# A change to a kernel

A Trainium2 kernel in raw Bass. Each change is traced through the code before it is run; then its result is given, and at the end why.

## The inputs

The reference program's inputs, by name, type and shape:

~~~text
L0_attn_x: float32 [4, 512, 256]
L0_attn_wq: float32 [256, 256]
L0_attn_bq: float32 [256]
L0_attn_wk: float32 [256, 256]
L0_attn_bk: float32 [256]
L0_attn_wv: float32 [256, 256]
L0_attn_bv: float32 [256]
L0_attn_wg: float32 [256, 256]
L0_attn_bg: float32 [256]
L0_attn_wo: float32 [256, 256]
L0_attn_bo: float32 [256]
L0_attn_gn_w: float32 [256]
L0_attn_gn_b: float32 [256]
L0_attn_gamma: float32 [16]
L0_ffn_gate_kernel: float32 [256, 8]
L0_ffn_w0_kernel: float32 [8, 256, 512]
L0_ffn_w1_kernel: float32 [8, 256, 512]
L0_ffn_wo_kernel: float32 [8, 512, 256]
L0_c: float32 [4, 256]
L0_wmod: float32 [256, 1536]
~~~

## The kernel

This version passes the check below. Parts that the changes do not touch are left out, as marked.

~~~python
from contextlib import ExitStack
import concourse.bass as bass
from concourse import mybir
F32 = mybir.dt.float32
I32 = mybir.dt.int32
U32 = mybir.dt.uint32
ALU = mybir.AluOpType
ACT = mybir.ActivationFunctionType
AX = mybir.AxisListType
P = 128
B, S, D = 4, 512, 256
H, DH = 16, 16
FT = D // P
HPT = H // FT
NC = S // P
NTOK = B * S
E, F = 8, 512
KF = F // P
TOPK = 2
EPS = 1e-5
COMB, TOK, BAT, ROW = D, D + E, D + E + 1, D + E + 2
META = ROW - D
# ... lines 23 to 28 stand in the diff
TAIL = [("st0", "dve"), ("h2T0", "act"), ("h2T1", "act"), ("logits", "dve"), ("st1", "dve"), ("rank", "dve"),
        ("st2", "dve"), ("gn", "dve"), ("wo01", "dve"), ("wo23", "dve")]
LATER = ("h2T0", "h2T1", "logits", "rank")
CREDIT = 2
class Ring:
    def __init__(self, items, banks, full, drained, later=()):
        self.names = [n for n, _ in items]
        self.who = [w for _, w in items]
        self.banks, self.full, self.drained, self.later = banks, full, drained, later
    def round(self, b, name):
        return b + 1 if name in self.later else b
    def bank(self, name):
        return self.banks[self.names.index(name) % 2]
    def filled(self, b, name):
        return self.round(b, name) * len(self.names) + (self.names.index(name) + 1)
    def drains(self, b, name):
        return self.count(self.round(b, name), self.names.index(name))
# ... lines 46 to 54 left out
def adaln_block(nc, x, wq, bq, wk, bk, wv, bv, wg, bg, wo, bo, gn_w, gn_b, gamma,
                gate_k, w0, w1, wo_e, c, wmod, out):
    ctx = ExitStack()
    with ctx:
        def sb(name, shape, dt=F32):
            return ctx.enter_context(nc.sbuf_tensor(name, shape, dt))
# ... lines 61 to 63 left out
        routed = nc.dram_tensor("routed", [PAD_ROW + P, ROW], F32, kind="Internal").ap()
        gb_dram = nc.dram_tensor("gb_dram", [B, D], F32, kind="Internal").ap()
        gsc_dram = nc.dram_tensor("gsc_dram", [B, 3 * D], F32, kind="Internal").ap()
        xs = sb("xs", [P, B * NC, D])
        wq_s, wk_s, wv_s, wg_s, wo_s = (sb(n, [P, FT, D]) for n in ("wq_s", "wk_s", "wv_s", "wg_s", "wo_s"))
# ... lines 69 to 76 left out
        ident, tri, ones, blk, blkavg = (sb(n, [P, P]) for n in ("ident", "tri", "ones", "blk", "blkavg"))
# ... lines 78 to 80 left out
        ebase_i, ebase = sb("ebase_i", [P, E], I32), sb("ebase", [P, E])
        tokid = sb("tokid", [P, B * NC], I32)
        batid = sb("batid", [P, B * NC], I32)
        tmpl = sb("tmpl", [P, ROW])
        saT, ca1T = sb("saT", [P, FT, B]), sb("ca1T", [P, FT, B])
        gsc = sb("gsc", [P, B, 3 * D])
        dmask = sb("dmask", [P, H, P])
# ... lines 88 to 92 left out
        hT = sb("hT", [P, FT, S])
# ... lines 94 to 98 left out
        sm = sb("sm", [P, 4, 4 * P])
# ... lines 100 to 107 left out
        h2 = sb("h2", [P, NC, ROW])
        h2T = hT
# ... lines 110 to 118 left out
        carry = sb("carry", [P, NC + 1, E])
        pos, posk, posf = sb("pos", [P, NC, E]), sb("posk", [P, 2, NC, E]), sb("posf", [P, 2, NC])
        idx = sb("idx", [P, 2, NC], I32)
        cnt, cnti, tls, stc, enc, bas = (sb("cnt", [E, 1]), sb("cnti", [E, 1], I32), sb("tls", [E, 1]),
# ... lines 123 to 143 stand in the diff
        def sems(names):
            return [sem(n) for n in names.split()]
        c_in, wmod_in, small_in, w_in, wo_in, we_in, gsc_in = sems("c_in wmod_in small_in w_in wo_in we_in gsc_in")
        x_in = sems("x_in0 x_in1 x_in2 x_in3")
        const_zero, const_ready, tmpl_ready, dve_const = sems("const_zero const_ready tmpl_ready dve_const")
        setup_chain, ln1_chain, front_chain, tail_chain, table_chain = sems(
            "setup_chain ln1_chain front_chain tail_chain table_chain")
        tanh_c, silu_ready, setup_pe, modT_ready, modrow_ready, bgh_ready, setup_done = sems(
            "tanh_c silu_ready setup_pe modT_ready modrow_ready bgh_ready setup_done")
        gb_out, gsc_out, tmpl_out = sems("gb_out gsc_out tmpl_out")
        var1, rstd1, xn_ready, qd_ready, qx_pool, qx_act, z_ready = sems(
            "var1 rstd1 xn_ready qd_ready qx_pool qx_act z_ready")
# ... lines 156 to 166 stand in the diff
        added, added_ok, pool_passed, dve_passed = sems("added added_ok pool_passed dve_passed")
        SMALL, CONSTS = 16 * 10, 12
        N_FRONT_CHAIN, N_TAIL_CHAIN = 4, 45
        def row_loads(i, s):
            if isinstance(i, int):
                return i // 2 + 1
            return loop_loads[0] + s // 2 + 1
# ... lines 174 to 190 stand in the diff
        x_v = x.rearrange("b (t p) d -> b p t d", p=P)
        out_v = out[0:NTOK, :].rearrange("(b t p) d -> b p t d", p=P, t=NC)
        wk_v = lambda w: w.rearrange("(k p) n -> p k n", p=P)
        col = lambda v: v.rearrange("(k p) -> p k", p=P)
# ... lines 195 to 200 stand in the diff
            for s, v in pairs:
                eng.wait_ge(s, v)
            eng.sem_inc(passed, 1)
# ... lines 204 to 209 left out
        def _(sp):
# ... lines 211 to 233 left out
            sp.wait_ge(tmpl_ready, 1)
            sp.dma_start(routed[PAD_ROW:PAD_ROW + P, :], tmpl[:, :]).then_inc(tmpl_out, 16)
            sp.wait_ge(setup_pe, 3)
# ... lines 237 to 263 stand in the diff
        @block.gpsimd
        def _(pool):
            g = nc.gpsimd
            for t, value in ((ident[:, :], 0.0), (tri[:, :], 1.0), (blk[:, :], 1.0), (hmask[:, :], 1.0),
                             (tmpl[:, :], 0.0)):
                last = g.memset(t, value)
            last.then_inc(const_zero, 1)
# ... lines 271 to 302 left out
            def group_power(b):
                wait(pool, tail.drains(b, "gn"))
                power(grs[:, :], gve[:, :], FT, grstd)
            def modulate(b):
                pool.wait_ge(var2, b + 1)
                power(rs2[:, :], ve2[:, :], NC, rstd2)
                hv = h2[:, :, 0:D]
                pool.wait_ge(h2n_ready, NC * b + NC)
                g.tensor_tensor(hv, hv, gsc[:, bass.ds(b, 1), 2 * D:3 * D].broadcast_to([P, NC, D]),
                                ALU.mult).then_inc(h2m_ready, 1)
                pool.wait_ge(h2m_ready, b + 1)
                g.tensor_tensor(hv, hv, gsc[:, bass.ds(b, 1), D:2 * D].broadcast_to([P, NC, D]),
                                ALU.add).then_inc(h2_ready, 1)
            def scatter(b, tiles):
                if 0 in tiles:
                    settle(pool, [(idx_ready, b + 1), (row_ready, b + 1)], pool_passed)
                for t in tiles:
                    for k in range(TOPK):
                        g.indirect_dma_start(routed, bass.IndirectOffsetOnAxis(ap=idx[:, k, t:t + 1], axis=0),
                                             h2[:, t, :], None).then_inc(scattered, 16)
            def scatter_done(b):
                pool.wait_ge(scattered, 16 * (TOPK * NC) * b + 16 * (TOPK * NC))
                pool.sem_inc(h2_free, 1)
# ... lines 326 to 336 left out
            with pool.Fori(0, B - 1) as b:
# ... lines 338 to 341 left out
                expand_q(b + 1, 2)
                scatter(b, (0,))
# ... lines 344 to 360 stand in the diff
                settle(pool, [(y_done, i + 3)], pool_passed)
                g.indirect_dma_start(out, bass.IndirectOffsetOnAxis(
                    ap=meta[s % 4][:, TOK - D:TOK - D + 1].bitcast(I32), axis=0), ey[s % 2], None,
# ... lines 364 to 376 stand in the diff
            a = nc.scalar
            act.wait_ge(c_in, 16)
            a.activation(c_t, c_s, ACT.Tanh, scale=0.5).then_inc(tanh_c, 1)
# ... lines 380 to 406 left out
            def expand_q(b, c):
# ... lines 408 to 410 left out
                for h in range(HPT):
                    a.activation(qx[:, 1, h * P:(h + 1) * P], qT[:, 1, c * P:(c + 1) * P], ACT.Copy,
                                 scale=hmask[:, h:h + 1]).then_inc(qx_act, 1)
            def group_normed(b):
                act.wait_ge(gn_ab, b + 1)
                for ft in range(FT):
                    a.activation(ro[:, ft, :], ret[ft][:, :], ACT.Identity, scale=gA[:, ft:ft + 1],
                                 bias=gB[:, ft:ft + 1]).then_inc(ro_ready, 1)
# ... lines 419 to 425 stand in the diff
            act.sem_inc(tail.drained["act"], CREDIT + 2)
            act.sem_inc(front.drained["act"], CREDIT)
            act.sem_inc(ro_ready, 2)
# ... lines 429 to 438 left out
            with act.Fori(0, B - 1) as b:
# ... lines 440 to 448 left out
                h2_features(b)
                top_tanh(b)
# ... lines 451 to 459 stand in the diff
                act.wait_ge(dn_full, i + 1)
                a.copy(eit[s % 2], ps[5][:, :].rearrange("p (k n) -> p k n", k=KF)).then_inc(it_act, 1)
# ... lines 462 to 474 stand in the diff
            class Chain:
                def __init__(self, s, per):
# ... lines 477 to 479 left out
                def inc(self, ins):
                    ins.then_inc(self.s, 1)
                    self.k += 1
                def value(self):
                    return self.s, self.b * self.per + self.k
                def wait(self):
                    dve.wait_ge(*self.value())
                def link(self, ins):
                    self.inc(ins)
                    self.wait()
# ... lines 490 to 577 left out
            def gates_and_rows(b):
# ... lines 579 to 584 left out
                for n, t0 in (("v01", 0), ("v23", 2)):
                    dve.wait_ge(front.full, front.filled(b, n))
                    for t in range(2):
                        ins = v.tensor_tensor(heads(vx[:, t0 + t, :], H // 2),
# ... lines 589 to 601 left out
            def chunk_dve(b, c, between=None):
                if c < NC - 1:
# ... lines 604 to 611 left out
                    if c:
# ... lines 613 to 615 left out
                        for ft in range(FT):
                            v.scalar_tensor_tensor(out=state[:, ft, :], in0=state[:, ft, :],
                                                   scalar=qdec[:, ft, P:P + 1], in1=stt[:, ft, :],
                                                   op0=ALU.mult, op1=ALU.add).then_inc(state_up, 1)
                for g in range(4):
# ... lines 621 to 623 left out
                    v.tensor_tensor(sm[:, g, :], sc[n % 2][:, :],
                                    dmask[:, 4 * g:4 * g + 4, :].rearrange("p h n -> p (h n)"),
                                    ALU.mult).then_inc(masked, 1)
                    if g == 1 and between is not None:
                        between()
            def group_norm(b):
                tl.start(b)
                settle(dve, [(pv_done, grp(b, 4 * NC) + 4)], dve_passed)
                for ft in range(FT):
                    tl.inc(v.bn_stats(gst[:, ft, :], ret[ft][:, :]))
                settle(dve, [tl.value()], dve_passed)
                tl.inc(v.bn_aggr(gmv[:, 0, :], gst[:, 0, :]))
# ... lines 636 to 638 left out
                tl.link(v.tensor_copy(gav[:, :, :], gb_[:, 0:2 * FT].rearrange("p (k m) -> p k m", k=FT)))
                tl.link(v.tensor_tensor(gd[:, :], gmv[:, :, 0], gav[:, :, 0], ALU.subtract))
                v.tensor_tensor(gd2[:, :], gd[:, :], gd[:, :], ALU.mult).then_inc(gn_dev, 1)
                dve.wait_ge(tail.full, tail.filled(b, "gn"))
                v.scalar_tensor_tensor(out=gve[:, :], in0=gb_[:, 8:8 + FT], scalar=EPS, in1=gav[:, :, 1],
                                       op0=ALU.add, op1=ALU.add).then_inc(tail.drained["dve"], 1)
                dve.wait_ge(grstd, b + 1)
                tl.link(v.scalar_tensor_tensor(out=gA[:, :], in0=grs[:, :], scalar=0.5, in1=gnw_s[:, :],
# ... lines 647 to 658 stand in the diff
                    tl.link(v.tensor_tensor(att, att, bo_bc[:, :].unsqueeze(1).broadcast_to([P, 2, D]), ALU.add))
                    tl.link(v.tensor_tensor(att, att, gsc[:, bass.ds(b, 1), 0:D].broadcast_to([P, 2, D]), ALU.mult))
                    xv = xs[:, bass.ds(NC * b + t0, 2), :]
                    v.tensor_tensor(xv, xv, att, ALU.add).then_inc(tail.drained["dve"], 1)
                settle(dve, [tail.drains(b, "wo23")], dve_passed)
                norm_stats(tl, NC * b, NC, 0, st2, mv2, ve2, var2)
            def second_norm(b):
                dve.wait_ge(rstd2, b + 1)
                dve.wait_ge(h2_free, b + 1)
                for t in range(NC):
                    v.tensor_scalar(h2[:, t, 0:D], tile_of_x(NC * b + t), mv2[:, t, 0:1], rs2[:, t:t + 1],
                                    ALU.subtract, ALU.mult).then_inc(h2n_ready, 1)
            def choose(b):
                dve.wait_ge(tail.full, tail.filled(b, "logits"))
                v.tensor_copy(lg[:, :, :], tail.bank("logits")[:, 0:NC * E].rearrange("p (t e) -> p t e", e=E))\
# ... lines 674 to 723 left out
            dve.sem_inc(tail.drained["dve"], 1)
            dve.wait_ge(rstd1, 2)
            dve.wait_ge(gsc_in, 16)
            with dve.Fori(0, B - 1) as b:
                chunk_dve(b, 2)
# ... lines 729 to 734 stand in the diff
                chunk_dve(b + 1, 0)
# ... lines 736 to 779 stand in the diff
                dve.wait_ge(added_ok, i + 1)
# ... lines 781 to 799 stand in the diff
                const = isinstance(i, int)
                if not (const and not 0 <= i - 1 < N_TILES):
                    hidden(i - 1, s - 1)
                if not (const and not 0 <= i - 2 < N_TILES):
                    weighted(i - 2, s - 2)
                if not (const and not 0 <= i + 1 < N_TILES):
# ... lines 806 to 813 stand in the diff
            pe.wait_ge(silu_ready, 1)
            pe.wait_ge(const_ready, CONSTS)
            for k in range(FT):
                last = tr(ps[4][:, k * B:(k + 1) * B], c_t[:, k * P:(k + 1) * P], ident[0:B, 0:B])
            last.then_inc(setup_pe, 1)
            pe.wait_ge(silu_ready, 2)
            pe.wait_ge(wmod_in, 16)
            for m in range(2 * FT):
                for k in range(FT):
                    last = mm(ps[5][:, m * B:(m + 1) * B], wmod_s[:, k, m * P:(m + 1) * P], siluT[:, k, :],
# ... lines 824 to 850 left out
            def rows_v_k(b):
                for n, t0 in (("v01", 0), ("v23", 2)):
                    wait(pe, front.free(b, n))
                    for t in range(2):
                        for k in range(FT):
                            last = mm(front.bank(n)[:, t * D:(t + 1) * D], hT[:, k, (t0 + t) * P:(t0 + t + 1) * P],
                                      wv_s[:, k, :], start=k == 0, stop=k == FT - 1)
                    last.then_inc(front.full, 1)
                wait(pe, front.drains(b, "k1"))
                for n, c0, m in (("kd01", 0, 2), ("kd2", 2, 1)):
                    wait(pe, front.free(b, n))
                    for c in range(m):
                        for ft in range(FT):
                            last = tr(front.bank(n)[:, c * D + ft * P:c * D + (ft + 1) * P],
                                      kT[:, ft, (c0 + c) * P:(c0 + c + 1) * P], ident[:, :])
                    last.then_inc(front.full, 1)
            def chunk_pe(b, c):
                cs = slice(c * P, (c + 1) * P)
                if c == 0:
                    pe.wait_ge(ro_ready, 2 * b + 2)
                    pe.wait_ge(qd_ready, 2 * b + 2)
                    wait(pe, front.drains(b, "kd2"))
                else:
                    if c == 1:
                        wait(pe, tail.drains(b, "st0"))
                        if isinstance(b, int) and b == 0:
                            pe.sem_inc(tail.full, 3)
# ... lines 878 to 882 left out
                if c < NC - 1:
                    n = f"st{c}"
                    wait(pe, tail.free(b, n))
                    for ft in range(FT):
                        last = mm(tail.bank(n)[:, ft * P:(ft + 1) * P], kd[:, c, ft * P:(ft + 1) * P],
                                  heads(vx[:, c, ft * D:(ft + 1) * D], HPT // 2), start=True, stop=True)
                    last.then_inc(tail.full, 1)
                for g in range(4):
# ... lines 891 to 893 left out
                    elif g == 2:
                        pe.wait_ge(qx_act, NC * HPT * b + HPT * (c + 1))
                    pe.wait_ge(masked, grp(b, n) + 1)
                    mm(sc[n % 2][:, :], kT[:, ft, cs], qx[:, ft, (g % 2) * 512:(g % 2 + 1) * 512],
                       start=True, stop=True).then_inc(scored, 1)
                for g in range(4):
                    n, ft = 4 * c + g, g // 2
                    pe.wait_ge(masked, grp(b, n) + (1 + 2))
                    for i in range(4):
                        j, q = (4 * (g % 2) + i) // 2, i % 2
                        at = ft * D + j * 4 * DH + q * 2 * DH
                        last = mm(ret[ft][32 * j:32 * j + 32, cs], vx[:, c, at:at + 2 * DH],
                                  sm[:, g, i * P:(i + 1) * P], start=c == 0 and q == 0, stop=q == 1,
                                  skip_group_check=True)
                    last.then_inc(pv_done, 1)
            def average(b):
                pe.wait_ge(gn_stat, b + 1)
                wait(pe, tail.free(b, "gn"))
                mm(tail.bank("gn")[:, 0:2 * FT], blkavg[:, :], gmv[:, :, :].rearrange("p k m -> p (k m)"),
                   start=True, stop=True).then_inc(gn_full, 1)
            def average_dev(b):
                pe.wait_ge(gn_dev, b + 1)
                mm(tail.bank("gn")[:, 8:8 + FT], blkavg[:, :], gd2[:, :], start=True, stop=True)\
                    .then_inc(tail.full, 1)
            def out_rows(b):
                pe.wait_ge(prod_ready, 2 * b + 2)
                for n, t0 in (("wo01", 0), ("wo23", 2)):
                    wait(pe, tail.free(b, n))
                    for t in range(2):
                        for k in range(FT):
# ... lines 924 to 937 stand in the diff
                    for k in range(FT):
                        last = mm(tail.bank("logits")[:, t * E:(t + 1) * E], h2T[:, k, t * P:(t + 1) * P],
                                  gate_s[:, k, :], start=k == 0, stop=k == FT - 1)
                last.then_inc(tail.full, 1)
            def rank(b):
                wait(pe, tail.free(b, "rank"))
                pe.wait_ge(msk_ready, b + 1)
                mv = msk[:, :, :].rearrange("p t e -> p (t e)")
                mm(tail.bank("rank")[:, 0:NC * E], tri[:, :], mv, start=True, stop=True)
                mm(tail.bank("rank")[:, 64:64 + NC * E], ones[:, :], mv, start=True, stop=True).then_inc(tail.full, 1)
# ... lines 948 to 959 left out
            with pe.Fori(0, B - 1) as b:
# ... lines 961 to 964 left out
                wait(pe, front.drains(b + 1, "hT1"))
# ... lines 966 to 968 left out
                out_rows(b)
                project(b + 1, "k", wk_s, [1])
# ... lines 971 to 1007 stand in the diff
                    last = tr(ps[4][:, k * P:(k + 1) * P], rows[s % 2][:, k * P:(k + 1) * P], ident[:, :])
# ... lines 1009 to 1015 stand in the diff
                pe.wait_ge(in_done, 2 * i + 6)
                pe.wait_ge(it_act, i + 1)
                for k in range(KF):
# ... lines 1019 to 1050 stand in the diff
def kernel(**inputs):
    import numpy as _np
# ... lines 1053 to 1065 left out
~~~

## The check

Each version is built for the chip and then run in the instruction-level simulator with its race detector on. The run must end, and the outputs must be finite and agree with the reference within bounds. A version can fail by a data race, a semaphore race, a deadlock, NaN or inf, wrong values, a read of memory that it has not written, or a refusal by the build. The simulator fills memory that was never written with NaN and refuses most reads of bytes that still belong to an earlier tile.

## Change 1, to the kernel above

~~~diff
--- before.py
+++ after.py
@@ -23,6 +23,8 @@
 REGION = NTOK + P
 PAD_ROW = E * REGION
 N_TILES = (NTOK * TOPK + E * (P - 1)) // P
+EARLY = 10
+assert EARLY <= ((B - 1) * S * TOPK - E * (P - 1)) // P
 WE = FT * F * 2 + KF * D
 FRONT = [("hT0", "act"), ("hT1", "act"), ("q0", "act"), ("q1", "act"), ("k0", "act"), ("k1", "act"),
          ("g0", "act"), ("g1", "act"), ("v01", "dve"), ("v23", "dve"), ("kd01", "dve"), ("kd2", "dve")]
@@ -123,21 +125,25 @@
                                          sb("stc", [E, 1]), sb("enc", [E, 1]), sb("bas", [E, 1]))
         ecol_i, ecol, tile_i, tile_f = (sb("ecol_i", [E, 1], I32), sb("ecol", [E, 1]),
                                         sb("tile_i", [E, N_TILES], I32), sb("tile_f", [E, N_TILES]))
-        ge, ine, row0 = (z[0:E, 0, 64 * u:64 * u + N_TILES] for u in range(3))
-        tab = z[0:E, 1, 0:2 * N_TILES].rearrange("e (a n) -> e a n", a=2)
-        tabi = sb("tabi", [1, 2, N_TILES], I32)
+        ge, ine, row0 = (hT[0:E, 0, 64 * u:64 * u + N_TILES] for u in range(3))
+        tab = hT[0:E, 1, 0:2 * N_TILES].rearrange("e (a n) -> e a n", a=2)
+        tabi = [sb(f"tabi{u}", [1, 2, N_TILES], I32) for u in range(2)]
+        base0, tlf, done = sb("base0", [E, 1]), sb("tlf", [E, 1]), sb("done", [E, 1])
         padr, padi = sb("padr", [1, E]), sb("padi", [1, E], I32)
-        rows = [h2[:, 0, :], h2[:, 1, :]]
+        rows = [w[:, :, :].rearrange("p k n -> p (k n)")[:, 0:ROW] for w in (wq_s, wk_s)]
         rT = [xn[:, 2 * u, :].rearrange("p (k n) -> p k n", k=FT) for u in range(2)]
         eth = [sm[:, u, :] for u in range(2)]
-        ein = [sm[:, 2 + u, :] for u in range(2)]
+        ein = [dmask[:, 4 * u:4 * u + 4, :].rearrange("p h n -> p (h n)") for u in range(2)]
         eit = [qx[:, u, 0:F].rearrange("p (k n) -> p k n", k=KF) for u in range(2)]
-        ey = [hT[:, u, 0:D] for u in range(2)]
-        gbr = [hT[:, u, D:2 * D] for u in range(2)]
+        ey = [wg_s[:, u, :] for u in range(2)]
+        gbr = [wv_s[:, u, :] for u in range(2)]
         meta = [sb(f"meta{u}", [P, META]) for u in range(4)]
         ps = [ctx.enter_context(nc.psum_tensor(f"ps{i}", [P, 512], F32)) for i in range(8)]
         ret = [ps[0], ps[1]]
         sc = [ps[2], ps[3]]
+        up_ps = [[ps[2], ps[3]], [ps[0], ps[1]]]
+        down_ps = ps[6][:, 0:D]
+        table_ps = ps[7][:, D:2 * D]
         front = Ring(FRONT, [ps[4], ps[5]], sem("front_full"), {"act": sem("front_act"), "dve": sem("front_dve")})
         tail = Ring(TAIL, [ps[6], ps[7]], sem("tail_full"), {"act": sem("tail_act"), "dve": sem("tail_dve")},
                     LATER)
@@ -156,11 +162,12 @@
         scored, masked, pv_done, state_up = sems("scored masked pv_done state_up")
         gn_stat, gn_full, gn_dev, grstd, gn_ab, ro_ready, prod_ready = sems(
             "gn_stat gn_full gn_dev grstd gn_ab ro_ready prod_ready")
-        x2_out, var2, rstd2, h2n_ready, h2m_ready, h2_ready, row_ready = sems(
-            "x2_out var2 rstd2 h2n_ready h2m_ready h2_ready row_ready")
+        x2_out, x2_last, var2, rstd2, h2n_ready, h2m_ready, h2_ready, row_ready = sems(
+            "x2_out x2_last var2 rstd2 h2n_ready h2m_ready h2_ready row_ready")
         vd_ready, vt_ready, msk_ready, idx_ready, scattered, h2_free = sems(
             "vd_ready vt_ready msk_ready idx_ready scattered h2_free")
-        pad_ready, pad_out, tls_ready, table_pe, tab_ready = sems("pad_ready pad_out tls_ready table_pe tab_ready")
+        pad_ready, pad_early, pad_out, tls_ready, table_pe, tab_ready = sems(
+            "pad_ready pad_early pad_out tls_ready table_pe tab_ready")
         row_in, gbr_in = sems("row_in0 row_in1"), sems("gbr_in0 gbr_in1")
         rt_full, rt_dve, row_used, up0_full, up1_full, th_done, in_done, it_full, it_act, dn_full, y_done = sems(
             "rt_full rt_dve row_used up0_full up1_full th_done in_done it_full it_act dn_full y_done")
@@ -174,17 +181,20 @@
         def gbr_value(i, s):
             return gbr_in[s % 2], 16 * row_loads(i, s)
         loop_loads = [None]
-        def run_steps(eng, step):
-            lead = 2
-            loops = (N_TILES - 1 - lead) // 4
-            for i in range(lead):
+        def run_steps(eng, step, first=0):
+            loops = (N_TILES - 1 - EARLY) // 4
+            for i in range(first, EARLY):
                 step(i, i)
+            if eng is not nc.scalar:
+                eng.wait_ge(tab_ready, 4)
             with eng.Fori(0, loops) as j:
                 loop_loads[0] = 2 * j
-                for s in range(lead, lead + 4):
+                for s in range(EARLY, EARLY + 4):
                     step(4 * j + s, s)
-            for i in range(lead + 4 * loops, N_TILES + 2):
+            for i in range(EARLY + 4 * loops, N_TILES + 2):
                 step(i, i)
+        def table(i):
+            return tabi[0] if isinstance(i, int) and i < EARLY else tabi[1]
         def heads(ap, pairs):
             base = [list(d) for d in ap.ap]
             return bass.AP(ap.tensor, ap.offset, [base[0], [4 * DH, pairs], [3 * DH, 2], [1, DH]])
@@ -195,6 +205,8 @@
         wmod_v = wk_v(wmod)
         we_v = [(0, w0, FT, F), (FT * F, w1, FT, F), (2 * FT * F, wo_e, KF, D)]
         w0e = lambda e, k: we[:, e, k * F:(k + 1) * F]
+        def h2T_bank(b, ft):
+            return ps[7] if isinstance(b, int) and b == B - 1 else tail.bank(f"h2T{ft}")
         def wait(eng, pair):
             eng.wait_ge(pair[0], pair[1])
         def settle(eng, pairs, passed):
@@ -237,27 +249,38 @@
             sp.wait_ge(gb_out, 16)
             load_expert(E - 2)
             load_expert(E - 1)
-            with sp.Fori(0, B) as b:
+            def store_x(b, done_sem):
                 wait(sp, tail.drains(b, "wo23"))
                 sp.dma_start(out_v[bass.ds(b, 1)].rearrange("b p t d -> p (b t) d"),
-                             xs[:, bass.ds(b * NC, NC), :]).then_inc(x2_out, 16)
-            sp.wait_ge(pad_ready, 1)
-            for e in range(E):
-                r = sp.value_load(padi[0:1, e:e + 1], min_val=0, max_val=PAD_ROW - P)
-                sp.dma_start(routed[bass.ds(r, P), :], tmpl[:, :]).then_inc(pad_out, 16)
+                             xs[:, bass.ds(b * NC, NC), :]).then_inc(done_sem, 16)
+            with sp.Fori(0, B - 1) as b:
+                store_x(b, x2_out)
+            def load_rows(i, s):
+                r = sp.value_load(table(i)[0:1, 0, bass.ds(i, 1)], min_val=0, max_val=PAD_ROW)
+                sp.wait_ge(row_used, i + 1)
+                sp.dma_start(rows[s % 2], routed[bass.ds(r, P), :]).then_inc(row_in[s % 2], 16)
             sp.wait_ge(tab_ready, 2)
+            sp.wait_ge(h2_free, B)
+            for i in range(EARLY):
+                load_rows(i, i)
+                if i == 2:
+                    store_x(B - 1, x2_last)
+                if i == 7:
+                    sp.wait_ge(pad_ready, 1)
+                    for e in range(E):
+                        r = sp.value_load(padi[0:1, e:e + 1], min_val=0, max_val=PAD_ROW - P)
+                        sp.dma_start(routed[bass.ds(r, P), :], tmpl[:, :]).then_inc(pad_out, 16)
+            sp.wait_ge(tab_ready, 4)
             sp.wait_ge(tmpl_out, 16)
             sp.wait_ge(pad_out, 16 * E)
             sp.wait_ge(scattered, 16 * TOPK * NC * B)
-            def load_rows(i, s, n):
-                r = sp.value_load(tabi[0:1, 0, bass.ds(i, 1)], min_val=0, max_val=PAD_ROW)
-                sp.wait_ge(row_used, i + 1)
-                sp.dma_start(rows[s % 2], routed[bass.ds(r, P), :]).then_inc(row_in[s % 2], 16)
-            with sp.Fori(0, N_TILES // 4) as j:
-                for s in range(4):
-                    load_rows(4 * j + s, s, 2 * j + s // 2)
-            for i in range(N_TILES // 4 * 4, N_TILES):
-                load_rows(i, i, i // 2)
+            loads = (N_TILES - EARLY) // 4
+            with sp.Fori(0, loads) as j:
+                for s in range(EARLY, EARLY + 4):
+                    load_rows(4 * j + s, s)
+            for i in range(EARLY + 4 * loads, N_TILES):
+                load_rows(i, i)
+            sp.wait_ge(x2_last, 16)
             sp.wait_ge(x2_out, 16 * B)
             sp.wait_ge(gb_out, 16)
             sp.wait_ge(added, 16 * N_TILES)
@@ -344,17 +367,13 @@
                 expand_q(b + 1, 3)
                 scatter(b, (1, 2, 3))
                 scatter_done(b)
-            group_power(B - 1)
-            modulate(B - 1)
-            scatter(B - 1, range(NC))
-            scatter_done(B - 1)
-            def fetch_gb(i, s, n):
+            def fetch_gb(i, s):
                 settle(pool, [(row_used, i + 3), (y_done, i + 1)], pool_passed)
                 g.indirect_dma_start(gbr[s % 2], None, gb_dram, bass.IndirectOffsetOnAxis(
                     ap=meta[s % 4][:, BAT - D:BAT - D + 1].bitcast(I32), axis=0)).then_inc(gbr_in[s % 2], 16)
             def add_rows(i, s, first=False, last=False):
                 if not last:
-                    fetch_gb(i + 1, s + 1, None)
+                    fetch_gb(i + 1, s + 1)
                 if not first:
                     pool.wait_ge(added, 16 * i)
                     pool.sem_inc(added_ok, 1)
@@ -364,13 +383,22 @@
                     compute_op=ALU.add).then_inc(added, 16)
             pool.sem_inc(added_ok, 4)
             pool.wait_ge(gb_out, 16)
-            pool.wait_ge(x2_out, 16 * B)
-            fetch_gb(0, 0, None)
-            add_rows(0, 0, first=True)
-            with pool.Fori(0, (N_TILES - 3) // 4) as j:
-                for s in range(1, 5):
+            pool.wait_ge(x2_out, 16 * (B - 1))
+            group_power(B - 1)
+            fetch_gb(0, 0)
+            modulate(B - 1)
+            for i in range(EARLY):
+                add_rows(i, i, first=i == 0)
+                if i == 2:
+                    scatter(B - 1, (0, 1))
+                if i == 3:
+                    scatter(B - 1, (2, 3))
+            pool.wait_ge(x2_last, 16)
+            loops = (N_TILES - 1 - EARLY) // 4
+            with pool.Fori(0, loops) as j:
+                for s in range(EARLY, EARLY + 4):
                     add_rows(4 * j + s, s)
-            for i in range(N_TILES - 2, N_TILES):
+            for i in range(EARLY + 4 * loops, N_TILES):
                 add_rows(i, i, last=i == N_TILES - 1)
         @block.scalar
         def _(act):
@@ -419,7 +447,7 @@
             def h2_features(b):
                 for ft in range(FT):
                     act.wait_ge(tail.full, tail.filled(b, f"h2T{ft}"))
-                    a.copy(h2T[:, ft, :], tail.bank(f"h2T{ft}")[:, :]).then_inc(tail.drained["act"], 1)
+                    a.copy(h2T[:, ft, :], h2T_bank(b, ft)[:, :]).then_inc(tail.drained["act"], 1)
             def top_tanh(b):
                 act.wait_ge(vd_ready, b + 1)
                 a.activation(vt[:, :], vd[:, :], ACT.Tanh, scale=0.5).then_inc(vt_ready, 1)
@@ -451,9 +479,6 @@
             b = B - 1
             expand_q(b, 2)
             expand_q(b, 3)
-            group_normed(b)
-            h2_features(b)
-            top_tanh(b)
             act.sem_inc(it_act, 1)
             def turn_back(i, s):
                 act.wait_ge(it_full, i + 3)
@@ -462,13 +487,20 @@
             def tanh_part(i, s):
                 act.wait_ge(up0_full, i + 1)
                 act.wait_ge(in_done, 2 * i + 2)
-                a.activation(eth[s % 2], ps[2 * (s % 2)][:, :], ACT.Tanh, scale=0.5).then_inc(th_done, 1)
+                a.activation(eth[s % 2], up_ps[s % 2][0][:, :], ACT.Tanh, scale=0.5).then_inc(th_done, 1)
             def act_step(i, s):
                 if not (isinstance(i, int) and not 0 <= i - 1 < N_TILES):
                     turn_back(i - 1, s - 1)
                 if not (isinstance(i, int) and i >= N_TILES):
                     tanh_part(i, s)
-            run_steps(act, act_step)
+            group_normed(b)
+            for i in range(4):
+                act_step(i, i)
+                if i == 2:
+                    h2_features(b)
+                if i == 3:
+                    top_tanh(b)
+            run_steps(act, act_step, first=4)
         @block.vector
         def _(dve):
             v = nc.vector
@@ -647,12 +679,13 @@
                                                op0=ALU.mult, op1=ALU.mult))
                 tl.link(v.tensor_tensor(gt[:, :], gav[:, :, 0], gA[:, :], ALU.mult))
                 v.tensor_tensor(gB[:, :], gnb_s[:, :], gt[:, :], ALU.subtract).then_inc(gn_ab, 1)
-            def attention_out(b):
+            def gated(b):
                 for ft in range(FT):
                     dve.wait_ge(ro_ready, 2 * b + (2 + ft + 1))
                     v.tensor_tensor(ro[:, ft, :], ro[:, ft, :],
                                     z[:, ft, :],
                                     ALU.mult).then_inc(prod_ready, 1)
+            def attention_out(b):
                 for n, t0 in (("wo01", 0), ("wo23", 2)):
                     dve.wait_ge(tail.full, tail.filled(b, n))
                     att = tail.bank(n)[:, :].rearrange("p (t d) -> p t d", t=2)
@@ -729,6 +762,7 @@
                 chunk_dve(b, 3, between=lambda: normed(b + 1))
                 group_norm(b)
                 decay_q(b + 1)
+                gated(b)
                 attention_out(b)
                 gates_and_rows(b + 1)
                 second_norm(b)
@@ -736,44 +770,47 @@
                 choose(b)
                 chunk_dve(b + 1, 1)
                 places(b)
-            b = B - 1
-            chunk_dve(b, 2)
-            chunk_dve(b, 3)
-            group_norm(b)
-            attention_out(b)
-            dve.sem_inc(tail.drained["dve"], 1)
-            second_norm(b)
-            choose(b)
-            dve.sem_inc(tail.drained["dve"], 1)
-            places(b)
             tb.start(0)
-            tb.link(v.tensor_tensor(padr[:, :], carry[0:1, 0, :], ebase[0:1, :], ALU.add))
-            v.tensor_copy(padi[:, :], padr[:, :]).then_inc(pad_ready, 1)
-            tb.link(v.tensor_scalar(bas[:, :], ecol[:, :], float(REGION), float(-PAD_ROW), ALU.mult, ALU.add))
-            dve.wait_ge(table_pe, 1)
-            tb.link(v.tensor_scalar(cnti[:, :], ps[2][0:E, 0:1], float(P - 1), None, ALU.add))
-            tb.link(v.tensor_scalar(cnti[:, :], cnti[:, :], 7, None, ALU.logical_shift_right))
-            v.tensor_copy(tls[:, :], cnti[:, :]).then_inc(tls_ready, 1)
-            dve.wait_ge(table_pe, 2)
-            dve.wait_ge(tls_ready, 1)
-            tb.inc(v.tensor_copy(stc[:, :], ps[3][0:E, 0:1]))
-            tb.link(v.tensor_tensor(enc[:, :], ps[3][0:E, 0:1], tls[:, :], ALU.add))
-            tb.inc(v.tensor_scalar(ge, tile_f[:, :], stc[:, 0:1], None, ALU.is_ge))
-            tb.link(v.scalar_tensor_tensor(out=bas[:, :], in0=stc[:, :], scalar=float(-P), in1=bas[:, :],
-                                           op0=ALU.mult, op1=ALU.add))
-            tb.inc(v.scalar_tensor_tensor(out=ine, in0=tile_f[:, :], scalar=enc[:, 0:1], in1=ge,
-                                          op0=ALU.is_lt, op1=ALU.mult))
-            tb.link(v.tensor_scalar(row0, tile_f[:, :], float(P), bas[:, 0:1], ALU.mult, ALU.add))
-            tb.inc(v.tensor_tensor(tab[:, 0, :], row0, ine, ALU.mult))
-            v.tensor_scalar(tab[:, 1, :], ine, ecol[:, 0:1], None, ALU.mult).then_inc(tls_ready, 1)
-            dve.wait_ge(table_pe, 3)
-            v.tensor_scalar(tabi[:, 0, :], ps[3][0:1, 128:128 + N_TILES], float(PAD_ROW), None,
-                            ALU.add).then_inc(tab_ready, 1)
-            v.tensor_copy(tabi[:, 1, :], ps[3][0:1, 128 + N_TILES:128 + 2 * N_TILES]).then_inc(tab_ready, 1)
-            dve.wait_ge(tab_ready, 2)
-            dve.sem_inc(row_used, 2)
-            dve.sem_inc(in_done, 4)
-            dve.sem_inc(y_done, 2)
+            def tiles_of_experts(rnd):
+                if rnd:
+                    tb.link(v.tensor_tensor(padr[:, :], carry[0:1, 0, :], ebase[0:1, :], ALU.add))
+                    v.tensor_copy(padi[:, :], padr[:, :]).then_inc(pad_ready, 1)
+                else:
+                    tb.link(v.memset(done[:, :], 0.0))
+                    v.tensor_scalar(base0[:, :], ecol[:, :], float(REGION), float(-PAD_ROW), ALU.mult, ALU.add)\
+                        .then_inc(pad_early, 1)
+            def tiles_before(rnd):
+                dve.wait_ge(table_pe, 3 * rnd + 1)
+                tb.link(v.tensor_scalar(cnti[:, :], table_ps[0:E, 0:1], float(P - 1) * rnd, None, ALU.add))
+                tb.link(v.tensor_scalar(cnti[:, :], cnti[:, :], 7, None, ALU.logical_shift_right))
+                tb.link(v.tensor_copy(tlf[:, :], cnti[:, :]))
+                v.tensor_tensor(tls[:, :], tlf[:, :], done[:, :], ALU.subtract).then_inc(tls_ready, 1)
+            def tile_columns(rnd):
+                dve.wait_ge(table_pe, 3 * rnd + 2)
+                dve.wait_ge(tls_ready, 2 * rnd + 1)
+                tb.link(v.tensor_scalar(stc[:, :], table_ps[0:E, 1:2], float(EARLY * rnd), None, ALU.add))
+                tb.inc(v.tensor_tensor(enc[:, :], stc[:, :], tls[:, :], ALU.add))
+                tb.link(v.scalar_tensor_tensor(out=bas[:, :], in0=stc[:, :], scalar=float(-P), in1=base0[:, :],
+                                               op0=ALU.mult, op1=ALU.add))
+                tb.inc(v.tensor_scalar(ge, tile_f[:, :], stc[:, 0:1], None, ALU.is_ge))
+                tb.link(v.scalar_tensor_tensor(out=bas[:, :], in0=done[:, :], scalar=float(P), in1=bas[:, :],
+                                               op0=ALU.mult, op1=ALU.add))
+                tb.inc(v.scalar_tensor_tensor(out=ine, in0=tile_f[:, :], scalar=enc[:, 0:1], in1=ge,
+                                              op0=ALU.is_lt, op1=ALU.mult))
+                tb.link(v.tensor_scalar(row0, tile_f[:, :], float(P), bas[:, 0:1], ALU.mult, ALU.add))
+                if not rnd:
+                    tb.link(v.tensor_scalar(done[:, :], stc[:, :], -1.0, float(EARLY), ALU.mult, ALU.add))
+                    tb.link(v.scalar_tensor_tensor(out=done[:, :], in0=done[:, :], scalar=0.0, in1=tls[:, :],
+                                                   op0=ALU.max, op1=ALU.min))
+                tb.link(v.tensor_tensor(tab[:, 0, :], row0, ine, ALU.mult))
+                v.tensor_scalar(tab[:, 1, :], ine, ecol[:, 0:1], None, ALU.mult).then_inc(tls_ready, 1)
+            def table_rows(rnd):
+                dve.wait_ge(table_pe, 3 * rnd + 3)
+                v.tensor_scalar(tabi[rnd][:, 0, :], table_ps[0:1, 128:128 + N_TILES], float(PAD_ROW), None,
+                                ALU.add).then_inc(tab_ready, 1)
+                v.tensor_copy(tabi[rnd][:, 1, :], table_ps[0:1, 128 + N_TILES:128 + 2 * N_TILES])\
+                    .then_inc(tab_ready, 1)
+                dve.wait_ge(tab_ready, 2 * rnd + 2)
             def take_rows(i, s):
                 dve.wait_ge(rt_full, i + 1)
                 v.tensor_copy(rT[s % 2], ps[4][:, 0:D].rearrange("p (k n) -> p k n", k=FT)).then_inc(rt_dve, 1)
@@ -781,19 +818,19 @@
                 v.tensor_copy(meta[s % 4][:, :].bitcast(I32), rows[s % 2][:, D:ROW].bitcast(I32)).then_inc(row_used, 1)
             def silu_mul(i, s):
                 dve.wait_ge(th_done, i + 1)
-                v.scalar_tensor_tensor(out=eth[s % 2], in0=eth[s % 2], scalar=1.0, in1=ps[2 * (s % 2)][:, :],
+                v.scalar_tensor_tensor(out=eth[s % 2], in0=eth[s % 2], scalar=1.0, in1=up_ps[s % 2][0][:, :],
                                        op0=ALU.add, op1=ALU.mult).then_inc(in_done, 1)
             def hidden(i, s):
                 dve.wait_ge(up1_full, i + 1)
                 dve.wait_ge(in_done, 2 * i + 5)
                 dve.wait_ge(it_full, i + 1)
-                v.tensor_tensor(ein[s % 2], eth[s % 2], ps[2 * (s % 2) + 1][:, :], ALU.mult).then_inc(in_done, 1)
+                v.tensor_tensor(ein[s % 2], eth[s % 2], up_ps[s % 2][1][:, :], ALU.mult).then_inc(in_done, 1)
             def weighted(i, s):
-                e = dve.value_load(tabi[0:1, 1, bass.ds(i, 1)], min_val=0, max_val=E - 1)
+                e = dve.value_load(table(i)[0:1, 1, bass.ds(i, 1)], min_val=0, max_val=E - 1)
                 dve.wait_ge(dn_full, i + 3)
                 wait(dve, gbr_value(i, s))
                 dve.wait_ge(added_ok, i + 3)
-                v.scalar_tensor_tensor(out=ey[s % 2], in0=ps[6 + s % 2][:, 0:D],
+                v.scalar_tensor_tensor(out=ey[s % 2], in0=down_ps,
                                        scalar=meta[s % 4][:, bass.ds(e, 1)], in1=gbr[s % 2],
                                        op0=ALU.mult, op1=ALU.mult).then_inc(y_done, 1)
             def dve_step(i, s):
@@ -806,8 +843,42 @@
                     take_rows(i + 1, s + 1)
                 if not (const and not 0 <= i < N_TILES):
                     silu_mul(i, s)
+            b = B - 1
+            tiles_of_experts(0)
+            tiles_before(0)
+            tile_columns(0)
+            table_rows(0)
+            dve.sem_inc(row_used, 2)
+            dve.sem_inc(in_done, 4)
+            dve.sem_inc(y_done, 2)
+            chunk_dve(b, 2)
+            chunk_dve(b, 3)
             take_rows(0, 0)
-            run_steps(dve, dve_step)
+            group_norm(b)
+            take_rows(1, 1)
+            gated(b)
+            silu_mul(0, 0)
+            hidden(0, 0)
+            attention_out(b)
+            dve.sem_inc(tail.drained["dve"], 1)
+            take_rows(2, 2)
+            silu_mul(1, 1)
+            second_norm(b)
+            for i in range(2, 8):
+                dve_step(i, i)
+                if i == 3:
+                    choose(b)
+                    dve.sem_inc(tail.drained["dve"], 1)
+                elif i == 4:
+                    places(b)
+                    tiles_of_experts(1)
+                elif i == 5:
+                    tiles_before(1)
+                elif i == 6:
+                    tile_columns(1)
+                elif i == 7:
+                    table_rows(1)
+            run_steps(dve, dve_step, first=8)
         @block.tensor
         def _(pe):
             mm, tr = nc.tensor.matmul, nc.tensor.transpose
@@ -924,14 +995,17 @@
                             last = mm(tail.bank(n)[:, t * D:(t + 1) * D], ro[:, k, (t0 + t) * P:(t0 + t + 1) * P],
                                       wo_s[:, k, :], start=k == 0, stop=k == FT - 1)
                     last.then_inc(tail.full, 1)
-            def router(b):
+            def turn_h2(b):
                 pe.wait_ge(h2_ready, b + 1)
                 for ft in range(FT):
                     n = f"h2T{ft}"
                     wait(pe, tail.free(b, n))
+                    if isinstance(b, int) and b == B - 1 and ft:
+                        wait(pe, tail.drains(b, "h2T0"))
                     for t in range(NC):
-                        last = tr(tail.bank(n)[:, t * P:(t + 1) * P], h2[:, t, ft * P:(ft + 1) * P], ident[:, :])
+                        last = tr(h2T_bank(b, ft)[:, t * P:(t + 1) * P], h2[:, t, ft * P:(ft + 1) * P], ident[:, :])
                     last.then_inc(tail.full, 1)
+            def router(b):
                 wait(pe, tail.free(b, "logits"))
                 wait(pe, tail.drains(b, "h2T1"))
                 for t in range(NC):
@@ -971,37 +1045,27 @@
                 project(b + 1, "g", wg_s)
                 rows_v_k(b + 1)
                 chunk_pe(b + 1, 0)
+                turn_h2(b)
                 router(b)
                 chunk_pe(b + 1, 1)
                 rank(b)
-            b = B - 1
-            chunk_pe(b, 2)
-            chunk_pe(b, 3)
-            average(b)
-            average_dev(b)
-            out_rows(b)
-            wait(pe, tail.drains(b, "wo23"))
-            pe.sem_inc(tail.full, 1)
-            router(b)
-            wait(pe, tail.drains(b, "logits"))
-            pe.sem_inc(tail.full, 1)
-            rank(b)
-            pe.wait_ge(pad_ready, 1)
-            mm(ps[2][0:E, 0:1], carry[:, 0, :], ident[:, 0:1], start=True, stop=True).then_inc(table_pe, 1)
-            pe.wait_ge(tls_ready, 1)
-            mm(ps[3][0:E, 0:1], tri[0:E, 0:E], tls[:, :], start=True, stop=True).then_inc(table_pe, 1)
-            pe.wait_ge(tls_ready, 2)
-            mm(ps[3][0:1, 128:128 + 2 * N_TILES], ones[0:E, 0:1], tab[:, :, :].rearrange("e a n -> e (a n)"),
-               start=True, stop=True).then_inc(table_pe, 1)
-            pe.wait_ge(tab_ready, 2)
-            wait(pe, tail.drains(B - 1, "rank"))
-            pe.wait_ge(we_in, 16 * 3 * E)
-            pe.sem_inc(it_full, 2)
-            pe.sem_inc(dn_full, 2)
+            def counts(rnd):
+                if rnd:
+                    pe.wait_ge(pad_ready, 1)
+                else:
+                    pe.wait_ge(pad_early, 1)
+                mm(table_ps[0:E, 0:1], carry[:, 0, :], ident[:, 0:1], start=True, stop=True).then_inc(table_pe, 1)
+            def firsts(rnd):
+                pe.wait_ge(tls_ready, 2 * rnd + 1)
+                mm(table_ps[0:E, 1:2], tri[0:E, 0:E], tls[:, :], start=True, stop=True).then_inc(table_pe, 1)
+            def fold(rnd):
+                pe.wait_ge(tls_ready, 2 * rnd + 2)
+                mm(table_ps[0:1, 128:128 + 2 * N_TILES], ones[0:E, 0:1], tab[:, :, :].rearrange("e a n -> e (a n)"),
+                   start=True, stop=True).then_inc(table_pe, 1)
             def weights(e, o, n):
                 return we[:, bass.ds(e, 1), o:o + n].rearrange("p a n -> p (a n)")
-            def turn_rows(i, s, n):
-                pe.wait_ge(row_in[s % 2], 16 * n)
+            def turn_rows(i, s):
+                pe.wait_ge(row_in[s % 2], 16 * row_loads(i, s))
                 if not (isinstance(i, int) and i < 1):
                     pe.wait_ge(rt_dve, i)
                 for k in range(FT):
@@ -1009,7 +1073,7 @@
                 last.then_inc(rt_full, 1)
             def up(i, s, e, which, done):
                 for k in range(FT):
-                    last = mm(ps[2 * (s % 2) + which][:, :], rT[s % 2][:, k, :],
+                    last = mm(up_ps[s % 2][which][:, :], rT[s % 2][:, k, :],
                               weights(e, (which * FT + k) * F, F), start=k == 0, stop=k == FT - 1)
                 last.then_inc(done, 1)
             def turn_hidden(i, s):
@@ -1019,32 +1083,61 @@
                     last = tr(ps[5][:, k * P:(k + 1) * P], ein[s % 2][:, k * P:(k + 1) * P], ident[:, :])
                 last.then_inc(it_full, 1)
             def down(i, s):
-                e = pe.value_load(tabi[0:1, 1, bass.ds(i, 1)], min_val=0, max_val=E - 1)
+                e = pe.value_load(table(i)[0:1, 1, bass.ds(i, 1)], min_val=0, max_val=E - 1)
                 pe.wait_ge(it_act, i + 2)
-                pe.wait_ge(y_done, i + 1)
+                pe.wait_ge(y_done, i + 2)
                 for k in range(KF):
-                    last = mm(ps[6 + s % 2][:, 0:D], eit[s % 2][:, k, :], weights(e, 2 * FT * F + k * D, D),
+                    last = mm(down_ps, eit[s % 2][:, k, :], weights(e, 2 * FT * F + k * D, D),
                               start=k == 0, stop=k == KF - 1)
                 last.then_inc(dn_full, 1)
-            def pe_step(i, s):
+            def pe_step(i, s, between=None):
                 const = isinstance(i, int)
                 here = not (const and i >= N_TILES)
                 before = not (const and not 0 <= i - 1 < N_TILES)
                 if here:
-                    e = pe.value_load(tabi[0:1, 1, bass.ds(i, 1)], min_val=0, max_val=E - 1)
+                    e = pe.value_load(table(i)[0:1, 1, bass.ds(i, 1)], min_val=0, max_val=E - 1)
                     pe.wait_ge(rt_dve, i + 1)
                     pe.wait_ge(in_done, 2 * i + 2)
                     up(i, s, e, 0, up0_full)
+                if between is not None:
+                    between()
                 if before:
                     turn_hidden(i - 1, s - 1)
                 if not (const and i + 1 >= N_TILES):
-                    turn_rows(i + 1, s + 1, row_loads(i + 1, s + 1))
+                    turn_rows(i + 1, s + 1)
                 if here:
                     up(i, s, e, 1, up1_full)
                 if before:
                     down(i - 1, s - 1)
-            turn_rows(0, 0, 1)
-            run_steps(pe, pe_step)
+            b = B - 1
+            counts(0)
+            firsts(0)
+            fold(0)
+            chunk_pe(b, 2)
+            chunk_pe(b, 3)
+            pe.wait_ge(tab_ready, 2)
+            pe.wait_ge(we_in, 16 * 3 * E)
+            pe.sem_inc(it_full, 2)
+            pe.sem_inc(dn_full, 2)
+            turn_rows(0, 0)
+            average(b)
+            pe_step(0, 0, between=lambda: average_dev(b))
+            out_rows(b)
+            wait(pe, tail.drains(b, "wo23"))
+            pe.sem_inc(tail.full, 1)
+            pe_step(1, 1)
+            pe_step(2, 2)
+            turn_h2(b)
+            pe_step(3, 3, between=lambda: router(b))
+            def last_rank():
+                wait(pe, tail.drains(b, "logits"))
+                pe.sem_inc(tail.full, 1)
+                rank(b)
+            pe_step(4, 4, between=last_rank)
+            pe_step(5, 5, between=lambda: counts(1))
+            pe_step(6, 6, between=lambda: firsts(1))
+            pe_step(7, 7, between=lambda: fold(1))
+            run_steps(pe, pe_step, first=8)
 _INS = ["attn_x", "attn_wq", "attn_bq", "attn_wk", "attn_bk", "attn_wv", "attn_bv", "attn_wg", "attn_bg", "attn_wo",
         "attn_bo", "attn_gn_w", "attn_gn_b", "attn_gamma", "ffn_gate_kernel", "ffn_w0_kernel", "ffn_w1_kernel",
         "ffn_wo_kernel", "c", "wmod"]
~~~

### Trace

1. The hunks, in diff order.
   - Constants: `EARLY = 10` and an assert.
   - Buffers: table scratch moves from z to hT. tabi becomes a pair; base0, tlf and done are new. rows moves to wq_s/wk_s, ein to dmask, ey/gbr to wg_s/wv_s. up_ps, down_ps and table_ps are named on banks 2,3 / 0,1 / 6 / 7.
   - Semaphores x2_last and pad_early. run_steps is re-based on EARLY; `h2T_bank` is new.
   - SP: `store_x`, early row loads, late pads, final waits.
   - Pool: last batch interleaved with ten early tiles.
   - ACT: last group norm, h2 features and tanh interleaved.
   - DVE: two table rounds, `gated` split off, manual order of steps 0 to 7.
   - PE: `turn_h2` split off, counts/firsts/fold per round, manual order, a single down bank.

2. EARLY. (3·512·2 − 8·127)//128 = 2056//128 = 16, so the assert holds. N_TILES = (4096+1016)//128 = 39. Full tiles from batches 0 to 2 number at least 16, so ten early tiles need no padding and no batch 3 row.

3. Loop coverage. run_steps: loops = 28//4 = 7, covering 10..37, and the static tail covers 38..40. SP: loads = 29//4 = 7, covering 10..37, then 38. Pool: 10..37, then 38 with last=True. In the loop, `row_loads` gives 2j + s//2 + 1; at j=0, s=10 that is 6, and tile 10 is the sixth load in slot 0. These agree.

4. Can batch 3 start the first table? DVE's round 0 raises pad_early once. PE waits for 1, then raises table_pe to 1, 2 and 3 over the round; tls_ready goes 1, 2. Round 1 waits table_pe 4, 5, 6 and tls_ready 3, 4. tab_ready reaches 2, then 4. The counts meet.

5. Bank 7 under table_ps. Tail index parity puts h2T0, logits, rank, gn and wo23 on bank 7. counts(0) follows pad_early, which DVE issues after `places(2)`. Later PE writes to bank 7 follow masked waits that DVE can satisfy only after table_rows(0). counts(1) follows pad_ready, issued after `places(3)`. Closed.

6. Bank 6 under down_ps. down(0) runs in pe_step(1), after `wait(pe, tail.drains(b, "wo23"))`, so wo01 on bank 6 is drained too. down(i) now waits `y_done` at i+2: 2 for i=0 (seeded), 3 for i=1, which is weighted(0). For the last batch h2T1 goes to bank 7 and waits for h2T0's drain. Closed.

7. Banks 0 to 3 under up_ps. up(0) writes banks 2 and 3 after chunk_pe(3,3), whose value matmuls waited for every masked increment, so DVE's reads of sc are complete. up(1) writes ret after out_rows, which waited `prod_ready`, behind ACT's ro reads of ret. Bank 4 for turn_rows(0) lies behind the kd drains. Closed.

8. Reused SBUF. rows in wq_s/wk_s are loaded after tab_ready 2, which follows PE's matmuls of rounds up to projection 3. ein on dmask is written by DVE behind group_norm's wait on `pv_done`, whose value matmuls waited for every masked increment, so DVE's last read of dmask in chunk 3 is complete. Round 0 scratch in hT is read by fold(0) before ACT's h2_features(3), since those features depend on later PE work. Round 1 scratch follows choose(3), behind the logits matmuls that read h2T. Closed.

9. Does the early interleave block? DVE takes rows 0 (row_used 3), then group_norm, then row 1 (4). Pool's fetch_gb(0) needs row_used 3 and y_done 1; fetch_gb(1) needs row_used 4 and y_done 2, so both pass. add_rows(0) needs y_done 3, weighted(0) in DVE step 2. weighted(2) needs added_ok 5, seed 4 plus add_rows(1). Pool's scatter after add_rows(2) needs `places(3)`, which DVE runs after step 4; add_rows(2) needs y_done 5, given in that step. weighted(4) in step 6 needs the fetch of add_rows(3), which follows the first scatter. ACT does h2_features after step 2, and PE's turn_h2 is after pe_step(2); they pair. No cycle appears.

10. h2_free. second_norm(b) waits for b+1, so there is one seed. Three scatter_done calls bring it to 4, the value B that SP waits for before tile 0. The removed fourth scatter_done leaves no waiter that needs 5 in the printed lines.

11. x2_out and x2_last. Before, `with sp.Fori(0, B) as b` stored four times, 16 each, reaching 64, and the tail waited `sp.wait_ge(x2_out, 16 * B)`. After, the loop is:
   - `with sp.Fori(0, B - 1) as b: store_x(b, x2_out)`

   That is three trips with b = 0, 1, 2: 16, 32, 48. The upper end is exclusive, because the old loop over `Fori(0, B)` met exactly 16·B with rows for four batches. The fourth store is `store_x(B - 1, x2_last)`, which brings x2_last to 16. Pool's wait was lowered to `16 * (B - 1)` = 48, and Pool and SP both wait x2_last 16. These are consistent.

12. Does any wait still ask for the old total? After the row loads SP runs `sp.wait_ge(x2_last, 16)` and then the unchanged context line `sp.wait_ge(x2_out, 16 * B)`, that is 64. Could another instruction add 16? The printed changed sections name x2_out in an increment only through store_x's `done_sem`. The batch 3 call passes x2_last. An increment in omitted setup code would also have made the old waits at 16·B pass a store early. The Trainium skill says a full DMA completion brings 16, so three stores stop at 48. SP waits for 64 for ever.

13. Does anything precede this? SP reaches the wait only after issuing all 39 row loads, so the other engines can finish their work. SP itself never reaches `added`. Steps 5 to 9 give no earlier race. Parts of places, Ring and chunk code are left out and are not judged.

14. Weighing. The certain fault is the final SP wait: 48 available against 64 asked, on every schedule. The bank sharing and early tiles are closed by the lines quoted. The forecast is a run that cannot end.

Verdict before the run: it deadlocks (chance of passing: 3 in 100).

### Result

The version deadlocked.

~~~text
DeadlockException: Deadlock detected!
simulate(): machine quiescent with 5 timeline(s) still parked — deadlock:
  The program has branches, so an instruction said to be still to come may never run.
  Core 0: SP is stuck at I-506 (EventSemaphore, just after kernel.py:261): x2_out (Sem154) is 48 and must be >= 64. Everything found on this core that adds to it has run; SP I-119 (DMACopy, kernel.py:254) is the last in program order.
  Core 0: PL is stuck at I-4675 (EventSemaphore, just after kernel.py:381): barrier_Pool_Activation_PE_DVE_SP_gather (Sem96) is 3 and must be >= 4. SP I-4672 (Drain) would add 1, but comes 2 instructions after I-506, where SP is stuck.
  Core 0: ACT is stuck at I-4667 (EventSemaphore, just after kernel.py:486): barrier_Pool_Activation_PE_DVE_SP_release (Sem97) is 0 and must be >= 1. PL I-4676 (EventSemaphore) would add 4, but comes 1 instruction after I-4675, where PL is stuck.
  Core 0: DVE is stuck at I-4671 (EventSemaphore, just after kernel.py:833): barrier_Pool_Activation_PE_DVE_SP_release (Sem97) is 0 and must be >= 1. PL I-4676 (EventSemaphore) would add 4, but comes 1 instruction after I-4675, where PL is stuck.
  Core 0: PE is stuck at I-4669 (EventSemaphore, just after kernel.py:1090): barrier_Pool_Activation_PE_DVE_SP_release (Sem97) is 0 and must be >= 1. PL I-4676 (EventSemaphore) would add 4, but comes 1 instruction after I-4675, where PL is stuck.
~~~

## Trying a fix

Step 12 already found this fault: `sp.wait_ge(x2_out, 16 * B)` asks for 64, and SP's I-506 is parked with x2_out (Sem154) at 48. The barrier waits of PL, ACT, DVE and PE follow from SP. The repair must ask for the three stores counted there.

~~~diff
--- before.py
+++ after.py
@@ -282,5 +282,5 @@
                 load_rows(i, i)
             sp.wait_ge(x2_last, 16)
-            sp.wait_ge(x2_out, 16 * B)
+            sp.wait_ge(x2_out, 16 * (B - 1))
             sp.wait_ge(gb_out, 16)
             sp.wait_ge(added, 16 * N_TILES)
~~~

The wait becomes 48, the count that the message shows already reached, and `sp.wait_ge(x2_last, 16)` in front of it still covers the fourth store. The last wait, on `added` for 16 * N_TILES, matches one increment per tile, and Pool had already finished its own steps. No buffer or order changes. What remains is that the deadlock hid wrong values, since the outputs were not compared; the two-round table arithmetic reads as consistent. Chance of passing: 90 in 100.

The patched version gave wrong values.

~~~text
output 0 (4, 512, 256): relative error 2.788e-02 (under 2e-2 is asked for); farthest at (1, 310, 15): 1.246829867362976 for 0.7419686317443848
~~~

### A second try, on top of the first

The run shows that the first fault is gone: it ends, and a fault that the deadlock hid now shows as output 0 at 2.788e-02 against 2e-2. In `run_steps` the loop starts at step 10, where DVE's `weighted(i - 2, s - 2)` handles tiles 8 and 9 and PE's `down(i - 1, s - 1)` handles tile 9. There `i` is no int, so `table(i)` gives `tabi[1]`. Round 1 adds EARLY to `stc`, so `ine` is 0 below tile 10, and those entries name expert 0. Tile 9 gets its down weights, tiles 8 and 9 its gate column. Round 1's expert row must therefore keep round 0's first ten entries. Copying them in `table_rows` adds no steps. SP's loop reads only tiles from 10 on.

~~~diff
--- before.py
+++ after.py
@@ -807,7 +807,10 @@
             def table_rows(rnd):
                 dve.wait_ge(table_pe, 3 * rnd + 3)
+                if rnd:
+                    tb.link(v.tensor_copy(tabi[1][:, 1, 0:EARLY], tabi[0][:, 1, 0:EARLY]))
                 v.tensor_scalar(tabi[rnd][:, 0, :], table_ps[0:1, 128:128 + N_TILES], float(PAD_ROW), None,
                                 ALU.add).then_inc(tab_ready, 1)
-                v.tensor_copy(tabi[rnd][:, 1, :], table_ps[0:1, 128 + N_TILES:128 + 2 * N_TILES])\
+                v.tensor_copy(tabi[rnd][:, 1, EARLY * rnd:N_TILES],
+                              table_ps[0:1, 128 + N_TILES + EARLY * rnd:128 + 2 * N_TILES])\
                     .then_inc(tab_ready, 1)
                 dve.wait_ge(tab_ready, 2 * rnd + 2)
~~~

Tiles 8 and 9 now find their own expert in either table. The copy is linked, so DVE waits for it before both increments that bring tab_ready to 4, and PE's loop stands behind that count. Source entries were waited for at tab_ready 2, and the two writes to the expert row are disjoint. The counts of tab_ready stay; the link adds one to table_chain, which counts itself. Another numeric slip in a left-out part remains possible. Chance of passing: 92 in 100.

The patched version passed the check.

The pass confirms both edits together: the run ends and the outputs agree within bounds. The second was not run without the first, and the patched version was not run on a chip. It cures both faults: tiles 8 and 9 read their own expert in either table. It gives up no early tile; DVE gains one linked copy in round 1. In the loop's first trip `weighted` handles tile 8 at step 10 and tile 9 at step 11, not both at step 10 as the second try's wording suggests.

## Why change 1 failed

Two rules decide the case, and both come from the code. A wait must not exceed the sum of its increments. Before change 1 every store of a batch counted on `x2_out`, so a closing wait for B stores was met.

The second rule concerns the two tables: an entry must be right in whichever table its reader picks, and a stage that lags behind the step reads entries of earlier tiles. `table(i)` decides by whether the index is an int, not by the tile alone, so in the loop a tile below EARLY also goes to the second table. Before the change one `tabi` held every tile, so the lag of `down` and `weighted` across the loop's start did no harm.

On a chip the wait could not be met either: the Trainium skill's page on debugging hangs lists unsatisfiable semaphore waits as a cause of kernel hangs. The chip case is not run.

The trace in hindsight. The forecast of a deadlock was right, and steps 11 and 12 decided it. Step 13 also holds: the other engines reached the final barrier while SP stood before its wait on `added`. Step 12 argued about left-out setup code; the message settles that doubt, since it found no further increment. Step 10 inferred the seed of `h2_free` from the wait values because its line is not printed; SP's passing its wait for `h2_free` supports it.

The trace missed the second fault. Step 3 checked which steps and row loads the loops cover, but not which table the lagging stages read at the loop's first steps. Step 14's "The bank sharing and early tiles are closed by the lines quoted" is therefore false for the early tiles 8 and 9. The first try's forecast called the table arithmetic consistent; the arithmetic was, but the choice of table was not.

The bank and buffer arguments of steps 5 to 8 rest partly on left-out lines. The pass of the patched version supports them but does not prove them.

To carry over. When a change moves one trip of a loop's DMA onto a new semaphore, recount every wait on the old semaphore, the unchanged closing waits at the end of the queue included. When it splits a table between unrolled steps and a loop, check at the loop's first steps which table each lagging stage reads.
